# A change to a kernel

A Trainium2 kernel in Tile for eight cores. Each change is traced through the code before it is run; then its result is given, and at the end why.

## The inputs

From the reference program:

~~~python
kernel_name = 'mk_seq_postln_d1_jaxref_r8_fe37eb'
~~~

The reference program's inputs, by name, type and shape, before any split over the cores:

~~~text
L0_attn_hidden_states: bfloat16 [8, 1024, 128]
L0_attn_norm_w: bfloat16 [128]
L0_attn_norm_b: bfloat16 [128]
L0_attn_in_proj_w: bfloat16 [512, 128]
L0_attn_conv_w: bfloat16 [256, 1, 4]
L0_attn_conv_b: bfloat16 [256]
L0_attn_x_proj_w: bfloat16 [96, 256]
L0_attn_dt_proj_w: bfloat16 [256, 64]
L0_attn_dt_proj_b: bfloat16 [256]
L0_attn_A_log: bfloat16 [256, 16]
L0_attn_D: bfloat16 [256]
L0_attn_out_proj_w: bfloat16 [128, 256]
L0_ffn_mix_kernel: bfloat16 [3, 128]
L0_ffn_W1: bfloat16 [9, 128, 32]
L0_ffn_b1: bfloat16 [9, 32]
L0_ffn_W2: bfloat16 [9, 32, 128]
L0_ffn_b2: bfloat16 [9, 128]
L0_ffn_Wo1: bfloat16 [128, 32]
L0_ffn_bo1: bfloat16 [32]
L0_ffn_Wo2: bfloat16 [32, 9]
L0_ffn_bo2: bfloat16 [9]
L0_ffn_gamma: bfloat16 [128]
L0_ffn_beta: bfloat16 [128]
~~~

## The kernel

This version passes the check below. Lines that stand in the diff are not repeated here, as marked.

~~~python
import concourse.bass as bass
import concourse.tile as tile
from concourse import mybir
from concourse.masks import make_identity
F32 = mybir.dt.float32
FR = mybir.dt.float32r
BF = mybir.dt.bfloat16
ACT = mybir.ActivationFunctionType
ALU = mybir.AluOpType
AX = mybir.AxisListType
ENG = mybir.EngineType
B8 = ("core_a", "core_b", "hbm")
# ... lines 13 to 22 stand in the diff
def kernel(tc, ins, outs):
    nc = tc.nc
    g = {k[3:]: v for k, v in ins.items()}
    out = outs[0]
    V, S, G, T = nc.vector, nc.scalar, nc.gpsimd, nc.tensor
    with (
        tc.sbuf_pool(name="const", bufs=1) as cp,
        tc.sbuf_pool(name="work", bufs=1) as wp,
        tc.sbuf_pool(name="ring", bufs=2) as rp,
        tc.psum_pool(name="ps", bufs=1) as pp,
# ... lines 33 to 39 stand in the diff
        wx = cp.tile([96, 2, 128], BF, name="wx")
        wdt = cp.tile([128, 2, 64], BF, name="wdt")
        alog_ = cp.tile([128, 2, DS], BF, name="alog")
        dcol_ = cp.tile([128, 2], BF, name="dcol")
        wo = cp.tile([128, 2, 128], BF, name="wo")
        mk_ = cp.tile([128, 3], BF, name="mk")
        w1 = cp.tile([128, 9, 32], BF, name="w1")
        wo1 = cp.tile([128, 32], BF, name="wo1")
        w2 = cp.tile([99, 3, 128], BF, name="w2")
        wo2b = cp.tile([33, 9], BF, name="wo2b")
        bo1_ = cp.tile([32, 1], BF, name="bo1")
        b1_ = cp.tile([96, 3], BF, name="b1")
        gamb = cp.tile([128, 128], BF, name="gamb")
        betb = cp.tile([128, 128], BF, name="betb")
        idf = cp.tile([128, 128], F32, name="idf")
        idb = cp.tile([128, 128], BF, name="idb")
        mhalf = cp.tile([128, 8], F32, name="mhalf")
        zt = cp.tile([128, 512], F32, name="zt")
        col = cp.tile([128, 16], F32, name="col")
        nw, nb = col[:, 0:1], col[:, 1:2]
        cw = col[:, 2:10].rearrange("p (b k) -> p b k", b=2)
        cb, dtb = col[:, 10:12], col[:, 12:14]
        dcol = col[:, 14:16]
        winT = cp.tile([128, 512], F32, name="winT")
        wxT = cp.tile([128, 2, 96], F32, name="wxT")
        wdT = cp.tile([64, 256], F32, name="wdT")
        Aneg = cp.tile([128, 2, DS], F32, name="Aneg")
        dD = cp.tile([128, 2, 128], F32, name="dD")
        woT = cp.tile([128, 2, 128], FR, name="woT")
        cen2 = cp.tile([128, 128], BF, name="cen2")
        xT = wp.tile([128, 8, 128], BF, name="xT")
        WcT = cp.tile([128, 2, 4, 128], F32, name="WcT")
        w1m = cp.tile([128, 3, 3, 99], FR, name="w1m")
        wo1m = cp.tile([128, 3, 32], FR, name="wo1m")
        wo2 = cp.tile([33, 10], FR, name="wo2")
        pri = cp.tile([128, 9], F32, name="pri")
        idr = cp.tile([128, 128], FR, name="idr")
        rx = cp.tile([128, 384], FR, name="rx")
        rh = cp.tile([99, 3, 384], FR, name="rh")
        b1 = cp.tile([99, 3], F32, name="b1f")
        bo1 = cp.tile([32, 1], F32, name="bo1f")
        mk = cp.tile([128, 3], F32, name="mkf")
        hT = wp.tile([128, 3 + L], F32, name="hT")
# ... lines 83 to 101 stand in the diff
            Q(xb[:, 2:8, :], xsrc[:, 2:8, :])
            Q(w1[:], g["ffn_W1"][:, :, :].rearrange("p d m -> d p m"))
            Q(mk_[:], g["ffn_mix_kernel"][:, :].rearrange("k d -> d k"))
            Q(wo1[:], g["ffn_Wo1"][:, :])
            Q(wo[:], g["attn_out_proj_w"][:, :].rearrange("o (b d) -> o b d", b=2))
        def loads_c():
            for p3 in range(3):
                Q(w2[p3 * 32:(p3 + 1) * 32, :, :], g["ffn_W2"][:, :, :].rearrange("(a q) m d -> q m a d", q=3)[p3])
            Q(w2[96:99, :, :], g["ffn_b2"][:, :].rearrange("(a q) d -> q a d", q=3))
            Q(wo2b[0:32, :], g["ffn_Wo2"][:, :])
            Q(wo2b[32:33, :], g["ffn_bo2"][:].unsqueeze(0))
            Q(bo1_[:], g["ffn_bo1"][:].unsqueeze(1))
# ... lines 114 to 124 stand in the diff
            for b in range(2):
                for k in range(4):
                    wc = rp.tile([128, 128], F32, name="wc", tag="s128", bufs=6)
                    G.tensor_scalar(wc[:], win[:, b, :], cw[:, b, k:k + 1], None, ALU.mult)
                    if k == 0:
                        pt = pm()
                    T.transpose(pt[:, k * 128:(k + 1) * 128], wc[:], idf[:])
                S.copy(WcT[:, b].rearrange("p a b -> p (a b)"), pt[:])
                yield
        def prep2():
            V.tensor_scalar(cen2[:], idf[:], 2.0, -1.0 / 64.0, ALU.mult, ALU.add)
            pt = pm(BF)
            for b in range(2):
                T.transpose(pt[:, b * 128:b * 128 + 128], wo[:, b, :], idb[:])
            sm = rp.tile([128, 2], F32, name="sm")
            V.tensor_reduce(sm[:], pt[:, 0:256].rearrange("p (b m) -> p b m", b=2), AX.X, ALU.add)
            V.tensor_scalar(sm[:], sm[:], 1.0 / 128.0, None, ALU.mult)
            for b in range(2):
                V.tensor_scalar(woT[:, b, :], pt[:, b * 128:(b + 1) * 128], sm[:, b:b + 1], None, ALU.subtract)
            yield
            for h in range(2):
                pt = pm(BF)
                for i in range(4):
                    T.transpose(pt[:, i * 128:(i + 1) * 128], xb[:, h * 4 + i, :], idb[:])
                V.tensor_copy(xT[:, h * 4:h * 4 + 4, :], pt[:].rearrange("p (a b) -> p a b", a=4))
                yield
            V.tensor_copy(mk[:], mk_[:])
            V.tensor_copy(bo1[:], bo1_[:])
            V.memset(b1[:], 1.0)
            V.tensor_copy(b1[0:96, :], b1_[:])
            for k in range(3):
                V.memset(w1m[:, k, :, 96:99].bitcast(F32), 0.0)
                V.tensor_scalar(w1m[:, k, :, 0:96], w1[:].rearrange("d (a q) m -> d a (q m)", a=3), mk[:, k:k + 1], None, ALU.mult)
                V.tensor_scalar(wo1m[:, k, :], wo1[:], mk[:, k:k + 1], None, ALU.mult)
            yield
            V.memset(wo2[:].bitcast(F32), 0.0)
            V.tensor_copy(wo2[:, 0:9], wo2b[:])
            yield
            cen = rp.tile([128, 128], F32, name="cenf", bufs=1)
            V.tensor_scalar(cen[:], idf[:], -1.0 / 128.0, None, ALU.add)
            S.copy(rx[:, 0:128], cen[:])
            V.tensor_tensor(rx[:, 128:256], cen[:], gamb[:], ALU.mult)
            S.copy(rx[:, 256:384], idf[:])
            yield
            sm2 = rp.tile([99, 3], F32, name="sm2", bufs=1)
            V.tensor_reduce(sm2[:], w2[:], AX.X, ALU.add)
            V.tensor_scalar(sm2[:], sm2[:], 1.0 / 128.0, None, ALU.mult)
            V.tensor_tensor(rh[:, :, 0:128], w2[:], sm2[:].unsqueeze(2).broadcast_to([99, 3, 128]), ALU.subtract)
            V.tensor_tensor(rh[:, :, 128:256], rh[:, :, 0:128].bitcast(F32), gamb[0:99, :].unsqueeze(1).broadcast_to([99, 3, 128]), ALU.mult)
            V.memset(rh[0:96, :, 256:384].bitcast(F32), 0.0)
            S.copy(rh[96:99, :, 256:384], betb[96:99, :].unsqueeze(1).broadcast_to([3, 3, 128]))
            yield
        def rstd_of(var, n, tag):
            ve = rp.tile([128, n], F32, name="ve" + tag, tag="ve" + tag)
            V.tensor_scalar(ve[:], var, EPS, None, ALU.add)
            rs = rp.tile([128, n], F32, name="rs" + tag, tag="rs" + tag)
            G.tensor_tensor(rs[:], ve[:], mhalf[:, 0:n], ALU.pow)
            return rs
        def stats(src, n, tag):
            st = rp.tile([128, n, 6], F32, name="st" + tag, tag="st" + tag)
            mv = rp.tile([128, n, 2], F32, name="mv" + tag, tag="mv" + tag)
            for i in range(n):
                V.bn_stats(st[:, i, :], src(i))
                V.bn_aggr(mv[:, i, :], st[:, i, :])
            rs = rstd_of(mv[:, :, 1], n, tag)
            return mv, rs
        def negmean(mv, rs, n, tag):
            nm = rp.tile([128, n], F32, name="nm" + tag, tag="nm" + tag)
            V.scalar_tensor_tensor(nm[:], mv[:, :, 0], -1.0, rs[:], ALU.mult, ALU.mult)
            return nm
        fr = {}
        Bq, Cq = {}, {}
# ... lines 197 to 226 stand in the diff
            nb_c = Lc // 128
            u, dt, w, wT, xd, cd = alloc_front(0)
            make_identity(nc, idf[:])
            V.memset(hT[:, 0:3], 0.0)
# ... lines 231 to 237 stand in the diff
            pt = pm(BF)
            for b in range(4):
                T.transpose(pt[:, b * 128:(b + 1) * 128], win[:, b, :], idb[:])
            S.copy(winT[:], pt[:])
            S.copy(col[:], colb[:])
            nm = negmean(mv, rs, nb_c, "a%d" % nb_c)
            pt = pm()
            for i in range(nb_c):
                xh = rp.tile([128, 128], F32, name="xh", tag="s128", bufs=6)
                V.tensor_scalar(xh[:], xb[:, i, :], rs[:, i:i + 1], nm[:, i:i + 1], ALU.mult, ALU.add)
                T.transpose(pt[:, i * 128:(i + 1) * 128], xh[:], idf[:])
            V.tensor_scalar(hT[:, 3:3 + Lc], pt[:, 0:Lc], nw, nb, ALU.mult, ALU.add)
            S.activation(Aneg[:], alog_[:], ACT.Exp)
            G.tensor_scalar(Aneg[:], Aneg[:], -1.0, None, ALU.mult)
# ... lines 252 to 260 stand in the diff
            for b in range(2):
                pt = pm()
                T.matmul(pt[:, 0:Lc], winT[:, 256 + b * 128:256 + (b + 1) * 128], hT[:, 3:3 + Lc], start=True, stop=True)
                zp.append(pt)
            for b in range(2):
                acc, pt = accs[b]
                for k in range(2, -1, -1):
                    V.scalar_tensor_tensor(acc[:, 3 - k:], pt[:, 0:Lc - 3 + k], cw[:, b, k:k + 1], acc[:, 3 - k:], ALU.mult, ALU.add)
                if b == 0:
                    for bb in range(2):
                        S.activation(sz[:, bb, 0:Lc], zp[bb][:, 0:Lc], ACT.Silu)
                S.activation(u[:, b, 0:Lc], acc[:], ACT.Silu)
            pt = pm(BF)
            for b in range(2):
                T.transpose(pt[:, b * 96:b * 96 + 96], wx[:, b, :], idb[0:96, 0:96])
            V.tensor_copy(wxT[:].rearrange("p a b -> p (a b)"), pt[:, 0:192])
            pt = pm(BF)
            for b in range(2):
                T.transpose(pt[0:64, b * 128:b * 128 + 128], wdt[:, b, :], idb[:])
            V.tensor_copy(wdT[:], pt[0:64, 0:256])
            for b in range(2):
                V.tensor_scalar(dD[:, b, :], idf[:], dcol[:, b:b + 1], None, ALU.mult)
            pt = pm()
            for b in range(2):
                T.matmul(pt[0:96, 0:Lc], wxT[:, b, :], u[:, b, 0:Lc], start=(b == 0), stop=(b == 1))
            V.tensor_copy(xd[0:96, 0:Lc], pt[0:96, 0:Lc])
            Q(cd[:], xd[80:96, 0:Lc])
            fr[0] = (u, dt, wT, None, cd)
            ps = []
            for b in range(2):
# ... lines 291 to 311 stand in the diff
                V.tensor_tensor(w[:, b, 0:Lc], dt[:, b, 0:Lc], u[:, b, 0:Lc], ALU.mult)
                pt = pm()
                for i in range(nb_c):
                    T.transpose(pt[:, i * 128:(i + 1) * 128], w[:, b, i * 128:(i + 1) * 128], idf[:])
# ... lines 316 to 322 stand in the diff
            nb_c = Lc // 128
            b0 = t0 // 128
            cs = slice(t0, t0 + Lc)
            u, dt, w, wT, xd, cd = alloc_front(c)
            tag = "a%d_%d" % (nb_c, c)
            mv, rs = stats(lambda i: xb[:, b0 + i, :], nb_c, tag)
            yield
            nm = negmean(mv, rs, nb_c, tag)
            pt = pm()
            for i in range(nb_c):
                xh = rp.tile([128, 128], F32, name="xh", tag="s128", bufs=6)
                V.tensor_scalar(xh[:], xb[:, b0 + i, :], rs[:, i:i + 1], nm[:, i:i + 1], ALU.mult, ALU.add)
                T.transpose(pt[:, i * 128:(i + 1) * 128], xh[:], idf[:])
                if i % 2 == 1:
# ... lines 337 to 356 stand in the diff
                T.matmul(pt[0:96, 0:Lc], wxT[:, b, :], u[:, b, 0:Lc], start=(b == 0), stop=(b == 1))
            yield
            S.copy(xd[0:96, 0:Lc], pt[0:96, 0:Lc])
            Q(cd[:], xd[80:96, 0:Lc])
            bt = pm()
            for i in range(nb_c):
                T.transpose(bt[:, i * 32:(i + 1) * 32], xd[64:96, i * 128:(i + 1) * 128], idf[64:96, 64:96])
# ... lines 364 to 398 stand in the diff
            for i in range(nb_c):
                o = po[:, i * 128:(i + 1) * 128]
                T.matmul(o, xT[:, b0 + i, :], cen2[:], start=True, stop=False)
                for b in range(2):
                    T.matmul(o, yz[:, b, i * 128:(i + 1) * 128], woT[:, b, :], start=False, stop=(b == 1))
            yield
            for i in range(nb_c):
                o = po[:, i * 128:(i + 1) * 128]
                junk = rp.tile([128, 128], F32, name="junk", tag="s128", bufs=6)
                S.activation(junk[:], o, ACT.Square, accum_out=ssq[:, i:i + 1])
                if i % 2 == 1:
                    yield
            V.tensor_scalar(ssq[:], ssq[:], 1.0 / 128.0, EPS, ALU.mult, ALU.add)
            rs = rp.tile([128, nb_c], F32, name="rsb%d" % nb_c)
            G.tensor_tensor(rs[:], ssq[:], mhalf[:, 0:nb_c], ALU.pow)
            yield
            yield
            pt = pm()
            for i in range(nb_c):
                x1 = rp.tile([128, 128], F32, name="x1", tag="s128", bufs=6)
                S.activation(x1[:], po[:, i * 128:(i + 1) * 128], ACT.Copy, scale=rs[:, i:i + 1])
                T.transpose(pt[:, i * 128:(i + 1) * 128], x1[:], idf[:])
            yield
            S.copy(x1T[:, 1 + t0:1 + t0 + Lc], pt[:, 0:Lc])
            yield
        def ffn(blks):
            n = len(blks)
            N = n * 128
            t0 = blks[0] * 128
            pt = pm()
            for k in range(3):
                T.matmul(pt[0:32, 0:N], wo1m[:, k, :], x1T[:, t0 + k:t0 + k + N], start=(k == 0), stop=(k == 2))
            th = rp.tile([33, NFMAX], FR, name="th", bufs=1)
            V.memset(th[32:33, 0:N].bitcast(F32), 1.0)
            yield
            S.activation(th[0:32, 0:N], pt[0:32, 0:N], ACT.Tanh, bias=bo1[:, 0:1])
            ps = pm()
            for i in range(n):
                T.matmul(ps[:, i * 16:i * 16 + 10], th[:, i * 128:(i + 1) * 128], wo2[:], start=True, stop=True)
            yield
            sc = ps[:, 0:n * 16].rearrange("p (i k) -> p i k", k=16)[:, :, 0:9]
            mx = rp.tile([128, 4], F32, name="mx")
            V.tensor_reduce(mx[:, 0:n], sc, AX.X, ALU.max)
            oh = rp.tile([128, 4, 9], F32, name="oh")
            V.tensor_tensor(oh[:, 0:n, :], sc, mx[:, 0:n].unsqueeze(2).broadcast_to([128, n, 9]), ALU.is_equal)
            V.tensor_tensor(oh[:, 0:n, :], oh[:, 0:n, :], pri[:].unsqueeze(1).broadcast_to([128, n, 9]), ALU.mult)
            V.tensor_reduce(mx[:, 0:n], oh[:, 0:n, :], AX.X, ALU.max)
            ohx = rp.tile([128, 3, 3, 99], BF, name="ohx", bufs=1)
            o9 = oh[:, 0:n, :].rearrange("p i (a q) -> p i a q", a=3)
            for i in range(n):
                V.tensor_scalar(ohx[:, i, :, 96:99], o9[:, i], mx[:, i:i + 1], None, ALU.is_equal)
            yield
            for i in range(n):
                S.copy(
                    ohx[:, i, :, 0:96].rearrange("p a (q m) -> p a q m", q=3),
                    ohx[:, i, :, 96:99].unsqueeze(3).broadcast_to([128, 3, 3, 32]),
                )
            yield
            hm = rp.tile([99, 3, NFMAX], FR, name="hm", bufs=1)
            for a in range(3):
                ph = pm()
# ... lines 460 to 466 stand in the diff
                    T.matmul(pk[0:99, i * 128:(i + 1) * 128], ohx[:, i, a, :], idb[:], start=True, stop=True)
# ... lines 468 to 496 stand in the diff
                cc.remote_dma_broadcast_einops(every[:], ob[:], remote_sem=recv, repeat="R p i f -> S p R i f")
                cc.wait_inc(recv, 16, acquire=[every[:]])
            for i in range(n):
                nc.sync.dma_start(out[:, (blks[i]) * 128:(blks[i] + 1) * 128, :].rearrange("r p d -> p r d"), every[:, :, i, :])
            yield
# ... lines 502 to 508 stand in the diff
        bg = []
        posted = {}
        pend = []
        def step(gen):
            try:
                next(gen)
                return True
            except StopIteration:
                return False
        def run_bg(k):
            for _ in range(k):
                while bg:
                    if step(bg[0]):
                        break
                    bg.pop(0)
        def need_front(c):
            while c not in fr:
                if not step(fgen[c]):
                    assert c in fr
        pref = [1]
        def prefetch(limit):
            while pref[0] < min(limit, NCH * 4 - 1):
                gq = pref[0] + 1
                c, q = divmod(gq, 4)
                if c not in fr:
                    return
                bd_dma(c, q)
# ... lines 536 to 560 stand in the diff
            c, n, hc = pend.pop(0)
            t0, Lc = CHUNKS[c]
            if n == 0:
# ... lines 564 to 580 stand in the diff
                bg.insert(0, pgen())
# ... lines 582 to 631 stand in the diff
~~~

## The check

Each version is built for the chip and then run in the instruction-level simulator with its race detector on. The run must end, and the outputs must be finite and agree with the reference within bounds. A version can fail by a data race, a semaphore race, a deadlock, NaN or inf, wrong values, a read of memory that it has not written, or a refusal by the build. The simulator fills memory that was never written with NaN and refuses most reads of bytes that still belong to an earlier tile. Tile gives a tile its slot at its first write; tiles of one tag take their slots in the order in which the code first writes them, while other ready work may be reordered; a deadlock over slots is found when the kernel is built.

## Change 1, to the kernel above

~~~diff
--- before.py
+++ after.py
@@ -13,10 +13,10 @@
 L = 1024
 DS = 16
 EPS = 1e-5
-CHUNKS = [(0, 256), (256, 512), (768, 256)]
+CHUNKS = [(0, 256), (256, 256), (512, 256), (768, 256)]
 NCH = len(CHUNKS)
-LMAX = 512
-FFN_AFTER = [[[0]], [[1, 2], [3, 4]], [[5, 6, 7]]]
+LMAX = 256
+FFN_AFTER = [[[0]], [[1, 2]], [[3, 4]], [[5, 6, 7]]]
 NFMAX = 384
 def input_shard_spec():
     return {"L0_attn_hidden_states": (B8, None, None)}
@@ -33,7 +33,7 @@
         tc.tile_pool(name="dram", bufs=1, space=bass.MemoryType.DRAM) as dp,
     ):
         def pm(dt=F32):
-            return pp.tile([128, 512], dt, name="m", tag="m", bufs=2)
+            return pp.tile([128, 512], dt, name="m", tag="m", bufs=3)
         xb = cp.tile([128, 8, 128], BF, name="xb")
         win = cp.tile([128, 4, 128], BF, name="win")
         colb = cp.tile([128, 16], BF, name="colb")
@@ -83,19 +83,20 @@
         sz = wp.tile([128, 2, L], F32, name="sz")
         hl = wp.tile([128, DS, 2], F32, name="hl")
         x1T = wp.tile([128, L + 2], FR, name="x1T")
-        bdd = [dp.tile([Lc // 128, 128 * 2050], F32, name="bdd%d" % i) for i, (t0, Lc) in enumerate(CHUNKS[:2])]
+        bdd = dp.tile([2, 128 * 1024 + 256], F32, name="bdd")
         Q = nc.sync.dma_start
         xsrc = g["attn_hidden_states"][0].rearrange("(i p) d -> p i d", p=128)
         def loads_a():
+            P = nc.scalar.dma_start
             Q(xb[:, 0:2, :], xsrc[:, 0:2, :])
-            Q(win[:], g["attn_in_proj_w"][:, :].rearrange("(b p) m -> p b m", p=128))
+            P(win[:], g["attn_in_proj_w"][:, :].rearrange("(b p) m -> p b m", p=128))
             Q(colb[:, 0:1], g["attn_norm_w"][:].unsqueeze(1))
             Q(colb[:, 1:2], g["attn_norm_b"][:].unsqueeze(1))
-            Q(colb[:, 2:10].rearrange("p (b k) -> p b k", b=2), g["attn_conv_w"][:, 0, :].rearrange("(b p) k -> p b k", p=128))
+            P(colb[:, 2:10].rearrange("p (b k) -> p b k", b=2), g["attn_conv_w"][:, 0, :].rearrange("(b p) k -> p b k", p=128))
             Q(colb[:, 10:12], g["attn_conv_b"][:].rearrange("(b p) -> p b", p=128))
-            Q(colb[:, 12:14], g["attn_dt_proj_b"][:].rearrange("(b p) -> p b", p=128))
+            P(colb[:, 12:14], g["attn_dt_proj_b"][:].rearrange("(b p) -> p b", p=128))
             Q(colb[:, 14:16], g["attn_D"][:].rearrange("(b p) -> p b", p=128))
-            Q(wx[:], g["attn_x_proj_w"][:, :].rearrange("o (b d) -> o b d", b=2))
+            P(wx[:], g["attn_x_proj_w"][:, :].rearrange("o (b d) -> o b d", b=2))
             Q(wdt[:], g["attn_dt_proj_w"][:, :].rearrange("(b p) r -> p b r", p=128))
             Q(alog_[:], g["attn_A_log"][:, :].rearrange("(b p) n -> p b n", p=128))
         def loads_b():
@@ -114,11 +115,17 @@
             Q(b1_[:], g["ffn_b1"][:, :].rearrange("(a q) m -> (q m) a", q=3))
             Q(gamb[:], g["ffn_gamma"][:].unsqueeze(0).broadcast_to([128, 128]))
             Q(betb[:], g["ffn_beta"][:].unsqueeze(0).broadcast_to([128, 128]))
-        def zero_bdd(i):
-            for k in range(CHUNKS[i][1] // 128):
+        def zero_bdd():
+            for k in range(2):
                 Q(
-                    bdd[i][k][0:128 * 2048].rearrange("(t a x) -> t a x", t=128, x=512),
-                    zt[:].unsqueeze(1).broadcast_to([128, 4, 512]),
+                    bdd[k][0:128 * 1024].rearrange("(t a x) -> t a x", t=128, x=512),
+                    zt[:].unsqueeze(1).broadcast_to([128, 2, 512]),
+                )
+        def order(ops):
+            for x, y in zip(ops[1:], ops):
+                tc.add_manual_dep(
+                    x.ins, y.ins.name,
+                    mybir.DependencyInfo(mybir.DependencyClass.NoSync, mybir.DependencyReason.DATA), reason="group",
                 )
         def prep1():
             pts = []
@@ -197,30 +204,30 @@
         def bd_dma(c, q):
             t0, Lc = CHUNKS[c]
             nb_c = Lc // 128
-            bd = rp.tile([128, nb_c, 2, 128, 2], FR, name="Bd", tag="Bd", bufs=4)
-            src = bdd[c % 2][:, 0:128 * 2048].rearrange("i (t x) -> t i x", t=128)
-            Q(bd[:].bitcast(F32).rearrange("t i a j r -> t i (a j r)"), src[:, :, q * 512:(q + 1) * 512])
+            bd = rp.tile([128, nb_c, 64, 4], FR, name="Bd", tag="Bd", bufs=6)
+            src = bdd[:, 0:128 * 1024].rearrange("i (t x) -> t i x", t=128)
+            Q(bd[:].bitcast(F32).rearrange("t i j r -> t i (j r)"), src[:, :, q * 256:(q + 1) * 256])
             Bq[c, q] = bd
         def c_dma(c, q):
             t0, Lc = CHUNKS[c]
-            Cb = rp.tile([128, 4, Lc], F32, name="Cb", tag="Cb", bufs=3)
+            Cb = rp.tile([128, 4, Lc], F32, name="Cb", tag="Cb", bufs=6)
             Q(Cb[:], fr[c][4][4 * q:4 * q + 4, :].unsqueeze(0).broadcast_to([128, 4, Lc]))
             Cq[c, q] = Cb
         def alloc_front(c):
             u = rp.tile([128, 2, LMAX], F32, name="u")
             dt = rp.tile([128, 2, LMAX], F32, name="dt")
-            w = rp.tile([128, 2, LMAX], F32, name="w", tag="w", bufs=1)
+            w = rp.tile([128, 2, LMAX], F32, name="w", bufs=1)
             wT = rp.tile([128, LMAX // 128, 256], FR, name="wT")
             xd = rp.tile([99, LMAX], F32, name="xd", tag="xd", bufs=1)
             cd = dp.tile([DS, CHUNKS[c][1]], F32, name="cd%d" % c)
             return u, dt, w, wT, xd, cd
-        def diag_write(c, xd, pt, BT):
-            nb_c = CHUNKS[c][1] // 128
-            for i in range(nb_c):
-                Q(
-                    bdd[c % 2][i].rearrange("(t x) -> t x", t=128)[:, 0:2048].rearrange("t (a q) -> t a q", q=256)[:, :, 0:2],
-                    BT[:, i, :].rearrange("t (a r) -> t a r", r=2),
-                )
+        def diag_write(c, BT):
+            for i in range(CHUNKS[c][1] // 128):
+                for hf in range(2):
+                    Q(
+                        bdd[i][hf * 65536:hf * 65536 + 64 * 1028].rearrange("(s x) -> s x", s=64)[:, 0:1024].rearrange("s (a y) -> s a y", y=256)[:, :, 0:4],
+                        BT[hf * 64:(hf + 1) * 64, i, :].rearrange("t (a r) -> t a r", r=4),
+                    )
         def front0():
             c = 0
             t0, Lc = CHUNKS[0]
@@ -231,7 +238,7 @@
             V.memset(zt[:], 0.0)
             G.memset(mhalf[:], -0.5)
             loads_a()
-            zero_bdd(0)
+            zero_bdd()
             loads_b()
             V.tensor_copy(idb[:], idf[:])
             mv, rs = stats(lambda i: xb[:, i, :], nb_c, "a%d" % nb_c)
@@ -252,9 +259,9 @@
             V.tensor_copy(idr[:], idf[:])
             accs = []
             for b in range(2):
-                pt = pp.tile([128, LMAX], F32, name="y%d" % b, tag="y%d" % b, bufs=1)
+                pt = pp.tile([128, LMAX, 4], F32, name="v", tag="v", bufs=2).rearrange("p a b -> p (a b)")
                 T.matmul(pt[:, 0:Lc], winT[:, b * 128:(b + 1) * 128], hT[:, 3:3 + Lc], start=True, stop=True)
-                acc = rp.tile([128, LMAX], F32, name="cacc", tag="dA", bufs=6)[:, 0:Lc]
+                acc = rp.tile([128, LMAX], F32, name="cacc", tag="dA", bufs=14)[:, 0:Lc]
                 S.activation(acc[:], pt[:, 0:Lc], ACT.Identity, scale=cw[:, b, 3:4], bias=cb[:, b:b + 1])
                 accs.append((acc, pt))
             zp = []
@@ -291,21 +298,23 @@
                 pt = pm()
                 T.matmul(pt[:, 0:Lc], wdT[:, b * 128:(b + 1) * 128], xd[0:64, 0:Lc], start=True, stop=True)
                 ps.append(pt)
-            bt = pp.tile([128, LMAX], F32, name="y0", tag="y0", bufs=1)
+            bt = pm()
             for i in range(nb_c):
                 T.transpose(bt[:, i * 32:(i + 1) * 32], xd[64:96, i * 128:(i + 1) * 128], idf[64:96, 64:96])
             BT = rp.tile([128, LMAX // 128, DS], F32, name="BT")
             V.tensor_copy(BT[:, 0:nb_c, :], bt[:, 0:nb_c * 32].rearrange("p (i k) -> p i k", k=32)[:, :, 0:DS])
-            diag_write(0, xd, None, BT)
-            bd = rp.tile([128, nb_c, 2, 128, 2], FR, name="Bd", tag="Bd", bufs=4)
+            diag_write(0, BT)
+            bd = rp.tile([128, nb_c, 64, 4], FR, name="Bd", tag="Bd", bufs=6)
             Bq[0, 0] = bd
             for i in range(nb_c):
-                V.tensor_tensor(
-                    bd[:, i],
-                    idf[:].unsqueeze(1).unsqueeze(3).broadcast_to([128, 2, 128, 2]),
-                    BT[:, i, 0:4].rearrange("p (a r) -> p a r", r=2).unsqueeze(2).broadcast_to([128, 2, 128, 2]),
-                    ALU.mult,
-                )
+                for hf in range(2):
+                    hs_ = slice(hf * 64, hf * 64 + 64)
+                    V.tensor_tensor(
+                        bd[hs_, i],
+                        idf[hs_, hf * 64:hf * 64 + 64].unsqueeze(2).broadcast_to([64, 64, 4]),
+                        BT[hs_, i, 0:4].unsqueeze(1).broadcast_to([64, 64, 4]),
+                        ALU.mult,
+                    )
             c_dma(0, 0)
             for b in range(2):
                 S.activation(dt[:, b, 0:Lc], ps[b][:, 0:Lc], ACT.Softplus, bias=dtb[:, b:b + 1])
@@ -316,7 +325,6 @@
                 V.tensor_copy(wT[:, 0:nb_c, b * 128:(b + 1) * 128], pt[:, 0:Lc].rearrange("p (a b) -> p a b", b=128))
             bd_dma(0, 1)
             c_dma(0, 1)
-            zero_bdd(1)
             loads_c()
         def front(c):
             t0, Lc = CHUNKS[c]
@@ -337,20 +345,22 @@
                     yield
             S.activation(hT[:, 3 + t0:3 + t0 + Lc], pt[:, 0:Lc], ACT.Identity, scale=nw, bias=nb)
             yield
-            us = []
-            for b in range(2):
-                pt = pm()
-                us.append(pt)
-                for k in range(4):
-                    T.matmul(pt[:, 0:Lc], WcT[:, b, k, :], hT[:, t0 + k:t0 + k + Lc], start=(k == 0), stop=(k == 3))
-                    if k % 2 == 1:
-                        yield
-            for b in range(2):
-                S.activation(u[:, b, 0:Lc], us[b][:, 0:Lc], ACT.Silu, bias=cb[:, b:b + 1])
-            for b in range(2):
-                pt = pm()
-                T.matmul(pt[:, 0:Lc], winT[:, 256 + b * 128:256 + (b + 1) * 128], hT[:, 3 + t0:3 + t0 + Lc], start=True, stop=True)
-                S.activation(sz[:, b, cs], pt[:, 0:Lc], ACT.Silu)
+            zp = pm().rearrange("p (b t) -> p b t", b=2)
+            up = pm().rearrange("p (b t) -> p b t", b=2)
+            with tc.manual_schedule(engines={ENG.PE}):
+                for b in range(2):
+                    T.matmul(zp[:, b], winT[:, 256 + b * 128:256 + (b + 1) * 128], hT[:, 3 + t0:3 + t0 + Lc], start=True, stop=True)
+                for b in range(2):
+                    for k in range(4):
+                        T.matmul(up[:, b], WcT[:, b, k, :], hT[:, t0 + k:t0 + k + Lc], start=(k == 0), stop=(k == 3))
+            for _ in range(4):
+                yield
+            with tc.high_priority():
+                order([
+                    S.activation(u[:, 1, 0:Lc], up[:, 1], ACT.Silu, bias=cb[:, 1:2]),
+                    S.activation(u[:, 0, 0:Lc], up[:, 0], ACT.Silu, bias=cb[:, 0:1]),
+                    S.activation(sz[:, :, cs], zp, ACT.Silu),
+                ])
             yield
             pt = pm()
             for b in range(2):
@@ -364,35 +374,32 @@
             yield
             BT = rp.tile([128, LMAX // 128, DS], F32, name="BT")
             S.copy(BT[:, 0:nb_c, :], bt[:, 0:nb_c * 32].rearrange("p (i k) -> p i k", k=32)[:, :, 0:DS])
-            diag_write(c, xd, None, BT)
-            ps = []
-            for b in range(2):
-                pt = pm()
-                T.matmul(pt[:, 0:Lc], wdT[:, b * 128:(b + 1) * 128], xd[0:64, 0:Lc], start=True, stop=True)
-                ps.append(pt)
-            yield
-            yield
-            for b in range(2):
-                S.activation(dt[:, b, 0:Lc], ps[b][:, 0:Lc], ACT.Softplus, bias=dtb[:, b:b + 1])
-                V.tensor_tensor(w[:, b, 0:Lc], dt[:, b, 0:Lc], u[:, b, 0:Lc], ALU.mult)
-            yield
-            for h in range(0, nb_c, 2):
-                pt = pm()
-                for ii in range(2):
-                    for b in range(2):
-                        i = h + ii
-                        T.transpose(pt[:, (ii * 2 + b) * 128:(ii * 2 + b + 1) * 128], w[:, b, i * 128:(i + 1) * 128], idf[:])
-                yield
-                S.copy(wT[:, h:h + 2, :], pt[:].rearrange("p (a b) -> p a b", a=2))
+            diag_write(c, BT)
+            ps = pm().rearrange("p (b t) -> p b t", b=2)
+            with tc.manual_schedule(engines={ENG.PE}):
+                for b in range(2):
+                    T.matmul(ps[:, b], wdT[:, b * 128:(b + 1) * 128], xd[0:64, 0:Lc], start=True, stop=True)
+            yield
+            with tc.high_priority():
+                order([
+                    S.activation(dt[:, 1, 0:Lc], ps[:, 1], ACT.Softplus, bias=dtb[:, 1:2]),
+                    S.activation(dt[:, 0, 0:Lc], ps[:, 0], ACT.Softplus, bias=dtb[:, 0:1]),
+                ])
+            V.tensor_tensor(w[:], dt[:], u[:], ALU.mult)
+            yield
+            pt = pm()
+            for i in range(2):
+                for b in range(2):
+                    T.transpose(pt[:, (i * 2 + b) * 128:(i * 2 + b + 1) * 128], w[:, b, i * 128:(i + 1) * 128], idf[:])
+            S.copy(wT[:], pt[:].rearrange("p (a b) -> p a b", a=2))
             fr[c] = (u, dt, wT, None, cd)
             yield
         def post(c):
             t0, Lc = CHUNKS[c]
             nb_c = Lc // 128
             b0 = t0 // 128
-            yz = rp.tile([128, 2, LMAX], FR, name="yz", tag="w", bufs=1)
-            for b in range(2):
-                V.tensor_tensor(yz[:, b, 0:Lc], ypt[c][b][:, 0:Lc], sz[:, b, t0:t0 + Lc], ALU.mult)
+            yz = rp.tile([128, 2, LMAX], FR, name="yz", bufs=1)
+            V.tensor_tensor(yz[:], ypt[c][:], sz[:, :, t0:t0 + Lc], ALU.mult)
             yield
             po = pm()
             ssq = rp.tile([128, nb_c], F32, name="ssq%d" % nb_c)
@@ -460,7 +467,7 @@
                 for k in range(3):
                     T.matmul(ph[0:99, 0:N], w1m[:, k, a, :], x1T[:, t0 + k:t0 + k + N], start=(k == 0), stop=(k == 2))
                 yield
-                h1 = rp.tile([99, LMAX], F32, name="h1", tag="xd", bufs=1)
+                h1 = rp.tile([99, NFMAX], F32, name="h1")
                 S.activation(h1[:, 0:N], ph[0:99, 0:N], ACT.Identity, bias=b1[:, a:a + 1])
                 pk = pm()
                 for i in range(n):
@@ -468,29 +475,31 @@
                 V.tensor_tensor(hm[:, a, 0:N], h1[:, 0:N], pk[0:99, 0:N], ALU.mult)
                 yield
             ob = rp.tile([128, n, 128], BF, name="ob%d" % t0, bufs=1)
+            ssq = rp.tile([128, 4], F32, name="ssqc")
+            xg = rp.tile([128, 3, 256], F32, name="xg")
             for i in range(n):
                 pc = pm()
                 T.matmul(pc[:, 0:384], x1T[:, 1 + t0 + i * 128:1 + t0 + (i + 1) * 128], rx[:], start=True, stop=False)
                 for a in range(3):
                     T.matmul(pc[:, 0:384], hm[:, a, i * 128:(i + 1) * 128], rh[:, a, :], start=False, stop=(a == 2))
                 yield
-                ssq = rp.tile([128, 1], F32, name="ssqc")
                 junk = rp.tile([128, 128], F32, name="junk", tag="s128", bufs=6)
-                S.activation(junk[:], pc[:, 0:128], ACT.Square, accum_out=ssq[:])
-                xb1 = rp.tile([128, 128], F32, name="xb1", tag="s128", bufs=6)
-                S.copy(xb1[:], pc[:, 256:384])
-                V.tensor_scalar(ssq[:], ssq[:], 1.0 / 128.0, EPS, ALU.mult, ALU.add)
-                rs = rp.tile([128, 1], F32, name="rsc")
-                G.tensor_tensor(rs[:], ssq[:], mhalf[:, 0:1], ALU.pow)
+                S.activation(junk[:], pc[:, 0:128], ACT.Square, accum_out=ssq[:, i:i + 1])
+                S.copy(xg[:, i, :], pc[:, 128:384])
                 yield
-                t2 = rp.tile([128, 128], F32, name="t2", tag="s128", bufs=6)
-                V.scalar_tensor_tensor(t2[:], pc[:, 128:256], rs[:, 0:1], xb1[:], ALU.mult, ALU.add)
-                mv, rs = stats(lambda i: t2[:], 1, "d")
-                yield
-                nm = negmean(mv, rs, 1, "d")
-                yield
-                S.activation(ob[:, i, :], t2[:], ACT.Identity, scale=rs[:, 0:1], bias=nm[:, 0:1])
-                yield
+            V.tensor_scalar(ssq[:, 0:n], ssq[:, 0:n], 1.0 / 128.0, EPS, ALU.mult, ALU.add)
+            rs = rp.tile([128, 4], F32, name="rsc")
+            G.tensor_tensor(rs[:, 0:n], ssq[:, 0:n], mhalf[:, 0:n], ALU.pow)
+            yield
+            t2 = rp.tile([128, 3, 128], F32, name="t2")
+            for i in range(n):
+                V.scalar_tensor_tensor(t2[:, i, :], xg[:, i, 0:128], rs[:, i:i + 1], xg[:, i, 128:256], ALU.mult, ALU.add)
+            mv, rs = stats(lambda i: t2[:, i, :], n, "d%d" % n)
+            yield
+            nm = negmean(mv, rs, n, "d%d" % n)
+            for i in range(n):
+                V.tensor_scalar(ob[:, i, :], t2[:, i, :], rs[:, i:i + 1], nm[:, i:i + 1], ALU.mult, ALU.add)
+            yield
             every = rp.tile([128, 8, n, 128], BF, name="ev%d" % t0, bufs=1)
             with tc.collective(replica_groups=[list(range(8))], shared_outs=[every[:]], sems=1) as cc:
                 (recv,) = cc.sems
@@ -502,7 +511,7 @@
         def ffns(c):
             for blks in FFN_AFTER[c]:
                 yield from ffn(blks)
-        units = [(c, p, b) for c in range(NCH) for p in range(8) for b in range(2)]
+        units = [(c, q, b) for c in range(NCH) for q in range(4) for b in range(2)]
         NU = len(units)
         vt, da, ypt = {}, {}, {}
         fgen = {}
@@ -536,25 +545,27 @@
                 c_dma(c, q)
                 pref[0] = gq
         def do_v(k):
-            c, p, b = units[k]
+            c, q, b = units[k]
             t0, Lc = CHUNKS[c]
             need_front(c)
-            if (c, p // 2) not in Bq:
-                prefetch(c * 4 + p // 2)
+            if (c, q) not in Bq:
+                prefetch(c * 4 + q)
             wT = fr[c][2]
-            Bd = Bq[c, p // 2]
-            vp = pp.tile([128, LMAX, 2], F32, name="v", tag="v", bufs=2)
+            Bd = Bq[c, q]
+            vp = pp.tile([128, LMAX, 4], F32, name="v", tag="v", bufs=2)
             for i in range(Lc // 128):
-                T.matmul(vp[:, i * 128:(i + 1) * 128, :], wT[:, i, b * 128:(b + 1) * 128], Bd[:, i, p % 2], start=True, stop=True)
+                for hf in range(2):
+                    hs_ = slice(hf * 64, hf * 64 + 64)
+                    T.matmul(vp[:, i * 128 + hf * 64:i * 128 + (hf + 1) * 64, :], wT[hs_, i, b * 128:(b + 1) * 128], Bd[hs_, i], start=True, stop=True)
             vt[k] = vp
         def do_a(k):
-            c, p, b = units[k]
+            c, q, b = units[k]
             t0, Lc = CHUNKS[c]
             need_front(c)
             dt = fr[c][1]
-            for r in range(2):
-                n = 2 * p + r
-                dA = rp.tile([128, LMAX], F32, name="dA", tag="dA", bufs=6)
+            for r in range(4):
+                n = 4 * q + r
+                dA = rp.tile([128, LMAX], F32, name="dA", tag="dA", bufs=14)
                 S.activation(dA[:, 0:Lc], dt[:, b, 0:Lc], ACT.Exp, scale=Aneg[:, b, n:n + 1])
                 da[k, r] = dA
         def do_y():
@@ -564,17 +575,15 @@
                 if c > 0:
                     while not posted.get(c - 1):
                         run_bg(1)
+                ypt[c] = pp.tile([128, 2, LMAX], F32, name="y", tag="y", bufs=1)
+            y = ypt[c]
+            T.matmul(y[:], idr[:], hc, start=(n == 0), stop=(n == DS - 1))
+            if n == 0:
                 u = fr[c][0]
-                ypt[c] = []
                 for b in range(2):
-                    y = pp.tile([128, LMAX], F32, name="y%d" % b, tag="y%d" % b, bufs=1)
-                    T.matmul(y[:, 0:Lc], dD[:, b, :], u[:, b, 0:Lc], start=True, stop=False)
-                    ypt[c].append(y)
-            for b in range(2):
-                T.matmul(ypt[c][b][:, 0:Lc], idr[:], hc[:, b, 0:Lc], start=False, stop=(n == DS - 1))
+                    T.matmul(y[:, b, 0:Lc], dD[:, b, :], u[:, b, 0:Lc], start=False, stop=False)
             if n == DS - 1:
                 def pgen():
-                    first = True
                     for _ in post(c):
                         posted[c] = True
                         yield
@@ -582,50 +591,49 @@
                 bg.append(ffns(c))
         with tc.manual_schedule(engines={ENG.Activation, ENG.DVE, ENG.PE, ENG.Pool, ENG.SP}):
             front0()
-        AHEAD = 3
-        BGK = [3, 3, 3]
-        with tc.manual_schedule(engines={ENG.Activation}):
-            V.memset(x1T[:, 0:1].bitcast(F32), 0.0)
-            V.memset(x1T[:, L + 1:L + 2].bitcast(F32), 0.0)
-            G.iota(pri[:], pattern=[[-1, 9]], base=16, channel_multiplier=0, allow_small_or_imprecise_dtypes=True)
-            for c in range(1, NCH):
-                fgen[c] = front(c)
-            bg.append(prep1())
-            bg.append(fgen[1])
-            bg.append(prep2())
-            hs = {}
-            do_v(0)
-            for k in range(AHEAD):
-                do_a(k)
-            for k in range(NU):
-                c, p, b = units[k]
-                t0, Lc = CHUNKS[c]
-                if p == 0 and b == 0 and c > 0 and c + 1 < NCH:
-                    bg.append(fgen[c + 1])
-                prefetch(c * 4 + p // 2 + 2)
-                if k + 1 < NU:
-                    do_v(k + 1)
-                if k + AHEAD < NU:
-                    do_a(k + AHEAD)
-                if b == 0:
-                    hs = [rp.tile([128, 2, LMAX], F32, name="h", bufs=4) for _ in range(2)]
-                for r in range(2):
-                    n = 2 * p + r
-                    init = 0.0 if c == 0 else hl[:, n, b:b + 1]
-                    V.tensor_tensor_scan(hs[r][:, b, 0:Lc], da.pop((k, r))[:, 0:Lc], vt[k][:, 0:Lc, r], init, ALU.mult, ALU.add)
-                if b == 1:
-                    Cb = Cq[c, p // 2]
-                    for r in range(2):
-                        n = 2 * p + r
-                        hc = rp.tile([128, 2, LMAX], FR, name="hc", bufs=3)
-                        G.tensor_tensor(hc[:, :, 0:Lc], hs[r][:, :, 0:Lc], Cb[:, n % 4, :].unsqueeze(1).broadcast_to([128, 2, Lc]), ALU.mult)
-                        if c + 1 < NCH:
-                            S.copy(hl[:, n, :], hs[r][:, :, Lc - 1])
-                        pend.append((c, n, hc))
-                while len(pend) > (2 if b == 1 else 1):
-                    do_y()
-                run_bg(BGK[c])
-            while pend:
+        AHEAD = 2
+        BGK = 4
+        V.memset(x1T[:, 0:1].bitcast(F32), 0.0)
+        V.memset(x1T[:, L + 1:L + 2].bitcast(F32), 0.0)
+        G.iota(pri[:], pattern=[[-1, 9]], base=16, channel_multiplier=0, allow_small_or_imprecise_dtypes=True)
+        for c in range(1, NCH):
+            fgen[c] = front(c)
+        bg.append(prep1())
+        bg.append(fgen[1])
+        bg.append(prep2())
+        do_v(0)
+        for k in range(AHEAD):
+            do_a(k)
+        hp = {}
+        for k in range(NU):
+            c, q, b = units[k]
+            t0, Lc = CHUNKS[c]
+            if q == 0 and b == 0 and c > 0 and c + 1 < NCH:
+                bg.insert(0, fgen[c + 1])
+            prefetch(c * 4 + q + 3)
+            if k + 1 < NU:
+                do_v(k + 1)
+            if k + AHEAD < NU:
+                do_a(k + AHEAD)
+            if b == 0:
+                hp = [rp.tile([128, 2, 2, LMAX], F32, name="h", bufs=5) for _ in range(2)]
+            for r in range(4):
+                n = 4 * q + r
+                init = 0.0 if c == 0 else hl[:, n, b:b + 1]
+                V.tensor_tensor_scan(hp[r // 2][:, r % 2, b, 0:Lc], da.pop((k, r))[:, 0:Lc], vt[k][:, 0:Lc, r], init, ALU.mult, ALU.add)
+                if b == 1 and r % 2 == 1:
+                    Cb = Cq[c, q]
+                    h = hp[r // 2]
+                    hc = rp.tile([128, 2, 2, LMAX], FR, name="hc", bufs=4)
+                    G.tensor_tensor(hc[:], h[:], Cb[:, r - 1:r + 1, :].unsqueeze(2).broadcast_to([128, 2, 2, Lc]), ALU.mult)
+                    if c + 1 < NCH:
+                        G.tensor_copy(hl[:, n - 1:n + 1, :], h[:, :, :, Lc - 1])
+                    pend.append((c, n - 1, hc[:, 0]))
+                    pend.append((c, n, hc[:, 1]))
+                run_bg(1)
+            while len(pend) > (2 if b == 0 else 4):
                 do_y()
-            while bg:
-                run_bg(1)
+        while pend:
+            do_y()
+        while bg:
+            run_bg(1)
~~~

### Trace

1. Hunks in order.
- CHUNKS becomes four of 256, LMAX 256, FFN_AFTER four entries.
- `pm` goes from 2 to 3 bufs.
- `bdd` becomes one DRAM tile `[2, 131328]`; some loads move to the scalar queue; `zero_bdd` runs once; `order` is new.
- `Bd` becomes `[128, nb_c, 64, 4]` with 6 bufs, `Cb` 6 bufs; `diag_write` writes by halves.
- front0: `v` replaces `y0`/`y1`, and `bt` comes from `pm`; `Bd` is built per half.
- front: `zp`, `up`, `ps` each pack two groups in a bank; ACT order is pinned.
- post: `yz` covers both b. ffn: `xg`, `t2`, batched statistics.
- do_v: K=64 matmuls per half; do_a: 4 `dA`; do_y: one `y` bank.
- Main loop: ACT manual scheduling is gone, `h`/`hc` hold pairs.

2. PSUM space. `m` takes 3 × 2 KiB = 3 banks. `v` is 256 × 4 × 4 B = 4 KiB, two banks, × 2 = 4 banks. `y` is 2 × 256 × 4 = 2 KiB, 1 bank. That makes 8 of 8. SBUF: `Bd` goes from 4 × 8 KiB to 6 × 2 KiB, `Cb` stays 24 KiB, `h` and `hc` grow 4 KiB each, `u`/`dt`/`wT` halve. Growth is not a concern.

3. Does the half diagonal land correctly? Row s of half hf starts at hf·65536 + s·1028, element a·256 + r. With t = hf·64 + s this is t·1024 + a·256 + 4s + r, so `bd_dma` slice q reads j = s at column 4j + r. For s = 63, a = 3, r = 3 the column is 1023. The slice end is 65536 + 65792 = 131328, exactly the tile. Reads cover 0:131072, which `zero_bdd` wrote in full.

4. With one `bdd`, can `diag_write(c+1)` be coded before the reads of chunk c? At unit (0,0,0) `prefetch(3)` takes pref from 1 to 3, so (0,2) and (0,3) are coded before the first `run_bg`. At unit (1,0,0) `prefetch(7)` codes gq 4 to 7 before any step of `fgen[2]`; `fr[1]` is already set, because `do_v(k + 1)` called `need_front(1)` one unit earlier. Chunk 2 uses `prefetch(11)`, chunk 3 `prefetch(15)` with bound 15. Each chunk's reads precede the next chunk's writes in code, so the tracked dependency points the right way.

5. Do packed groups lose partial sums? The Trainium skill's PSUM page says `first_mm` clears the bits of the whole bank, not the data. In `up` the b=0 group ends at k=3 before b=1 starts, and `manual_schedule(engines={ENG.PE})` keeps that sequence. `zp` and `ps` hold single matmuls. In `y`, n=0 writes all 512 columns with start=True; then dD with start=False adds to set bits; n=1 to 15 add. Sums survive.

6. Slots. `dA`: AHEAD=2 means 12 live before scan k=0, against 14. `hc`: at a b=1 unit at most one old tile plus two new, against 4. `h`: two per q, 5 slots. `Bd` spans cur to cur+3, against 6. front0's `pm` order is ps0, ps1, bt; `bt` is copied before the next `pm`. `posted(c-1)` is met by stepping `pgen`, so `y` with one slot is free once `yz` is coded. For `m`, an interrupted front has coded the reads of `zp`/`up` by its eighth step, before `pgen` is inserted; other held tiles are freed by reads that need no later `m` tile. No cycle is visible.

7. Pair arithmetic. At r=1 `Cb[:, 0:2]` meets `hp[0]`, at r=3 `Cb[:, 2:4]` meets `hp[1]`; both b halves are written by then. `G.tensor_copy` takes SBUF operands only. `hl` for (n, b) is read by the scan before it is overwritten. FFN block 7 reads `x1T` to column 1026, whose last column is memset. `wT` from `pt` index (i·2+b)·128 matches its layout.

8. Are the new matmuls in `do_v` safe with each other? For i=0: hf=0 uses `wT[0:64]` and `Bd[0:64]` and writes `vp[:, 0:64, :]`, bytes 0 to 1023. hf=1 uses partitions 64:128 and writes `vp[:, 64:128, :]`, bytes 1024 to 2047. Both are in bank 0 of the tile, all four quadrants. The operand start partitions 0 and 64 put them in different row groups, so these are two row tiles of a 64-row tiling writing one bank.

9. Does anything order them? Columns are disjoint, no semaphore lies between, and both are on PE. The skill's TensorE page states that matmuls in distinct row groups run concurrently, starting about 4 ns apart; in-order completion does not separate their writes. Its PSUM page says different row tiles may not access one bank at the same time, that software must keep them apart, and that such a pair into one bank × quadrant raises the collision error at 4 or more columns. Here each has 256 columns. Tile gives two TensorE instructions queue order alone, and neither `start=True, stop=True` nor sharing `vp` adds a wait.

10. Was this already present? The old line used all 128 partitions of `wT[:, i, ...]`. The other short-K sites printed, `xd[64:96]` into `bt` and `xd[0:64]` into `ps`, keep one row tile per bank. The mix is new, and it occurs at i=0 and i=1 of every unit from `do_v(0)` on.

11. Weighing. Indexing, chunk order, slots and accumulation hold. Names such as `tc.high_priority` and a tile's own `rearrange` cannot be judged from the lines. The remaining fault is two unordered PE writes from row tiles 0 and 64 into one PSUM bank, met at the first `do_v`. The forecast is a PSUM bank conflict, reported as a race, with some doubt whether the detector models PE against PE.

Verdict before the run: it fails with a data race (chance of passing: 35 in 100).

### Result

The version failed with a data race.

~~~text
concourse.bass_interp.WorkerRaceCondition: Worker process crashed during simulation: 1 (exit code 1), 2 (exit code 1), 3 (exit code 1), 4 (exit code 1), 5 (exit code 1), 6 (exit code 1), 7 (exit code 1), 8 (exit code 1)
Worker 1 raised bass_rust.PsumBankConflict: PSUM bank conflict (core 0): PE WRITE(v_305) and the earlier PE WRITE(v_305) both use PSUM bank 3, partitions 0-31, and nothing orders them: the earlier instruction is PE instruction #31 and engine PE is only synchronized with PE instructions through #30. PSUM collision: two Tensor Engine matmuls from different row tiles (stationary operands at SBUF partitions 0 and 64, tiling mode 64x128) write the same PSUM bank quadrant (partitions 0-127 and 0-127) without ordering. The PE array runs different row tiles of one tiling mode concurrently; on trn2 thi [cut]
Prior Instruction I-306 :  PE Matmult wait:S[DVE_88]>=67 out=[dt.float32@v_305_set:[[1024, 128], [1, 256]]] in=[dt.float32r@Bd_268_set:[[512, 64], [1, 256]], dt.float32r@wT_159_set:[[512, 64], [1, 128]]] start_tensor_calc=True stop_tensor_calc=True tile_size=(64, 128) tile_position=(0, 0)  layer=timed_kernel
Current Instruction I-307 :  PE Matmult out=[dt.float32@v_305_set+256:[[1024, 128], [1, 256]]] in=[dt.float32r@Bd_268_set+32768:[[512, 64], [1, 256]], dt.float32r@wT_159_set+32768:[[512, 64], [1, 128]]] start_tensor_calc=True stop_tensor_calc=True tile_size=(64, 128) tile_position=(64, 0)  layer=timed_kernel
Prior Instruction Traceback:
File "kernel.py", line 604, in kernel
do_v(0)
File "kernel.py", line 559, in do_v
T.matmul(vp[:, i * 128 + hf * 64:i * 128 + (hf + 1) * 64, :], wT[hs_, i, b * 128:(b + 1) * 128], Bd[hs_, i], start=True, stop=True)
~~~

## Trying a fix

Steps 8 and 9 found it: I-306 and I-307 are the `hf` 0 and 1 matmuls into `v_305`, bank 3, from row tiles (0, 0) and (64, 0). Giving partition p the tokens 2p+i puts each half's 128 tokens in its own bank and leaves the scans unchanged.

~~~diff
--- before.py
+++ after.py
@@ -301,5 +301,5 @@
             bt = pm()
             for i in range(nb_c):
-                T.transpose(bt[:, i * 32:(i + 1) * 32], xd[64:96, i * 128:(i + 1) * 128], idf[64:96, 64:96])
+                T.transpose(bt[:, i * 32:(i + 1) * 32], xd[64:96, 0:Lc].rearrange("p (j s) -> p s j", s=2)[:, i, :], idf[64:96, 64:96])
             BT = rp.tile([128, LMAX // 128, DS], F32, name="BT")
             V.tensor_copy(BT[:, 0:nb_c, :], bt[:, 0:nb_c * 32].rearrange("p (i k) -> p i k", k=32)[:, :, 0:DS])
@@ -322,5 +322,5 @@
                 pt = pm()
                 for i in range(nb_c):
-                    T.transpose(pt[:, i * 128:(i + 1) * 128], w[:, b, i * 128:(i + 1) * 128], idf[:])
+                    T.transpose(pt[:, i * 128:(i + 1) * 128], w[:, b, 0:Lc].rearrange("p (j s) -> p s j", s=2)[:, i, :], idf[:])
                 V.tensor_copy(wT[:, 0:nb_c, b * 128:(b + 1) * 128], pt[:, 0:Lc].rearrange("p (a b) -> p a b", b=128))
             bd_dma(0, 1)
@@ -371,5 +371,5 @@
             bt = pm()
             for i in range(nb_c):
-                T.transpose(bt[:, i * 32:(i + 1) * 32], xd[64:96, i * 128:(i + 1) * 128], idf[64:96, 64:96])
+                T.transpose(bt[:, i * 32:(i + 1) * 32], xd[64:96, 0:Lc].rearrange("p (j s) -> p s j", s=2)[:, i, :], idf[64:96, 64:96])
             yield
             BT = rp.tile([128, LMAX // 128, DS], F32, name="BT")
@@ -391,5 +391,5 @@
             for i in range(2):
                 for b in range(2):
-                    T.transpose(pt[:, (i * 2 + b) * 128:(i * 2 + b + 1) * 128], w[:, b, i * 128:(i + 1) * 128], idf[:])
+                    T.transpose(pt[:, (i * 2 + b) * 128:(i * 2 + b + 1) * 128], w[:, b, 0:Lc].rearrange("p (j s) -> p s j", s=2)[:, i, :], idf[:])
             S.copy(wT[:], pt[:].rearrange("p (a b) -> p a b", a=2))
             fr[c] = (u, dt, wT, None, cd)
@@ -557,5 +557,5 @@
                 for hf in range(2):
                     hs_ = slice(hf * 64, hf * 64 + 64)
-                    T.matmul(vp[:, i * 128 + hf * 64:i * 128 + (hf + 1) * 64, :], wT[hs_, i, b * 128:(b + 1) * 128], Bd[hs_, i], start=True, stop=True)
+                    T.matmul(vp[:].rearrange("p (j s) r -> p s j r", s=2)[:, i, hf * 64:(hf + 1) * 64, :], wT[hs_, i, b * 128:(b + 1) * 128], Bd[hs_, i], start=True, stop=True)
             vt[k] = vp
         def do_a(k):
~~~

Row tile 0 now writes only columns 0:128 of `vp`, one bank, and row tile 64 only columns 128:256, the other bank. Both `w` and both `bt` transposes take the same stride-2 tokens, so `wT`, `BT` and `Bd` stay matched. No tile grows. The new risks are acceptance of the strided stationary and output patterns, and a later race in chunks 1 to 3, since the failed run stopped at the first unit. Chance of passing: 74 in 100.

The patched version passed the check.

The run confirms that the build accepts the strided transposes and outputs, and that no race or wrong value remains under the check; the patched version was not run on a chip. The patch cures the fault: each bank of `vp` now has one row tile. It adds no wait and keeps the K=64 split, the small `Bd` and the change's other lines. The five hunks were tested only together.

## Why change 1 failed

The deciding rule stands in the Trainium skill's PSUM page: different row tiles of one tiling mode may not write one bank × quadrant unordered. The page measured error 1004 at four or more fp32 columns; each matmul here has 256, so a chip is harmed too. Before the change one matmul over all 128 partitions of `wT[:, i, ...]` made each block, so only one row tile wrote the bank.

The trace in hindsight. The forecast was right, by the right cause. Steps 8 and 9 decided it.

Step 4 is false in "`prefetch(7)` codes gq 4 to 7": `prep1` takes two background steps and `fgen[1]` sets `fr[1]` in its thirteenth, at four steps a unit, so `fr[1]` is set in unit (0,1,1). In units (0,2,0) and (0,3,0) `prefetch(5)` and `prefetch(6)` then code gq 4 to 6, and only gq 7 remains. Step 4's reason for `fr[1]` is false too: `need_front(1)` found it already set. Its ordering conclusion stands.

Step 10's list of short-K sites is incomplete: `wx` over 96 partitions, `th` over 33 and `hm` over 99 are printed too. All three start at partition 0, so its conclusion that the mix is new stands.

The result settles step 11's doubt: the detector does model PE against PE. Step 11 left `tc.high_priority` and the tile's `rearrange` open; the patched version keeps both, so the build accepts them.

To carry over. When a matmul is split along its contraction into slices starting at different SBUF partitions, compute each output's PSUM bank and quadrants: writes from two row tiles of one tiling mode to one bank × quadrant must be ordered, and disjoint columns and PE queue order do not do that. Where nothing orders them, separate banks keep them apart.
